# A change to a kernel

A Trainium2 kernel in raw Bass. Each change is traced through the code before it is run; then its result is given, and at the end why.

## The inputs

From the reference program:

~~~python
kernel_name = 'mk_adaln_d2_jaxref_r4_6d61d8'
~~~

The reference program's inputs, by name, type and shape:

~~~text
L0_attn_query: float32 [4, 2048, 256]
L0_attn_Wq: float32 [256, 256]
L0_attn_bq: float32 [256]
L0_attn_Wk: float32 [256, 256]
L0_attn_bk: float32 [256]
L0_attn_Wv: float32 [256, 256]
L0_attn_bv: float32 [256]
L0_attn_Wo: float32 [256, 256]
L0_attn_bo: float32 [256]
L0_attn_proj: float32 [16, 64, 16]
L0_ffn_Wr: float32 [48, 256]
L0_ffn_W1: float32 [48, 4, 256, 256]
L0_ffn_b1: float32 [48, 4, 256]
L0_ffn_W2: float32 [48, 4, 256, 64]
L0_ffn_b2: float32 [48, 4, 64]
L0_c: float32 [4, 256]
L0_wmod: float32 [256, 1536]
L1_attn_A_log: float32 [16, 256]
L1_attn_B: float32 [16, 256]
L1_attn_C: float32 [256, 16]
L1_attn_D: float32 [256]
L1_ffn_W_r: float32 [256, 256]
L1_ffn_W_k: float32 [256, 256]
L1_ffn_W_v: float32 [256, 256]
L1_ffn_mu_r: float32 [256]
L1_ffn_mu_k: float32 [256]
L1_c: float32 [4, 256]
L1_wmod: float32 [256, 1536]
~~~

## The kernel

This version passes the check below. Parts that the changes do not touch are left out, as marked.

~~~python
from contextlib import ExitStack
from itertools import chain, islice
import concourse.bass as bass
from concourse import mybir
F32 = mybir.dt.float32
BF16 = mybir.dt.bfloat16
I32 = mybir.dt.int32
U16 = mybir.dt.uint16
ALU = mybir.AluOpType
ACT = mybir.ActivationFunctionType
AX_X = mybir.AxisListType.X
P = 128
B, N, D = 4, 2048, 256
T = B * N
NT = T // P
TB = N // P
KH = D // P
G = 4
NG = NT // G
BG = TB // G
H, J = 16, 64
DH = D // H
NPAIR = H // 2
VW = DH + 1
EX, S4, M, K4 = 48, 4, 256, 64
CAP = int(1.5 * T / EX)
CT = CAP // P
EG = 8
RADIX = 16
CHUNKS = P // EG
CHUNK = T // CHUNKS
LEVELS = 8
NGROUP = EX // EG
ROW = D + EX
NS = 16
HALF = T // 2
LN_EPS = 1e-05
EPS_FEAT, EPS_DEN = 0.0001, 0.01
# ... lines 39 to 45 left out
        self.sem, self.n = sem, 0
    def up(self):
        self.n += 1
        return self.n
# ... lines 50 to 54 left out
    def sem(self, name, stack=None):
        return (stack or self.stack).enter_context(self.nc.semaphore(name))
    def sems(self, name, n, stack=None):
        return [self.sem(f"{name}{i}", stack) for i in range(n)]
    def sbuf(self, name, shape, dtype=F32, stack=None):
        return (stack or self.stack).enter_context(self.nc.sbuf_tensor(name, shape, dtype))
def view(ap, *dims, at=0):
    return bass.AP(ap.tensor, ap.offset + at, [list(ap.ap[0]), *[list(d) for d in dims]])
# ... lines 63 to 71 left out
    for _ in range(steps):
# ... lines 73 to 75 left out
    for _ in stage:
# ... lines 77 to 79 left out
    c.ident = c.sbuf("ident", [P, P])
# ... lines 81 to 107 left out
    for low, high in runs[:-1]:
# ... lines 109 to 118 left out
        for part in range(n):
# ... lines 120 to 143 left out
        return chain(*[steps("key", g, 8) for g in range(b * BG, (b + 1) * BG)])
# ... lines 145 to 165 left out
def attention(c, a, x, hrow, logits_dram, logit_tops, mod_drams, mods_stored, acc):
    nc = c.nc
    pe, act, dve, pool, sp = nc.tensor, nc.scalar, nc.vector, nc.gpsimd, nc.sync
    ps = c.ps
# ... lines 170 to 173 left out
    with ExitStack() as st:
        used = []
        def sem(name):
            used.append(c.sem(name, st))
            return used[-1]
        def sems(name, n):
            return [sem(f"{name}{i}") for i in range(n)]
        def sb(name, shape, dtype=F32):
            return c.sbuf(name, shape, dtype, stack=st)
# ... lines 183 to 210 left out
        def tb(name, shape):
            return c.sbuf(name, shape, stack=tmp)
# ... lines 213 to 429 left out
        for name, part, i in order:
# ... lines 431 to 447 left out
        def work(step, n=0):
            return WORK[(first_use[step] + n) % 2]
        def work_emptied(step, n=0):
# ... lines 451 to 941 left out
# ... lines 942 to 948 stand in the diff
def experts(c, a, logits_dram, logit_tops, hrow, acc, idx_dram, conv, kernel_dram):
    nc = c.nc
    pe, act, dve, pool, sp = nc.tensor, nc.scalar, nc.vector, nc.gpsimd, nc.sync
    W1, b1, W2, b2 = (a[f"L0_ffn_{n}"] for n in ("W1", "b1", "W2", "b2"))
    ps = c.ps
    SK = S4 * KH
    PW = RADIX * EG
    NW, NX = 3, 6
    MC = D // 4
    CH = CONV_CH
    I16 = mybir.dt.int16
    TURN, SEL, HID, LIST, OUT, BACK = 0, 1, (2, 3, 4), 5, 6, 7
    with ExitStack() as st:
        used = []
        def sem(name):
            used.append(c.sem(name, st))
            return used[-1]
        def sems(name, n):
            return [sem(f"{name}{i}") for i in range(n)]
        def sb(name, shape, dtype=F32):
            return c.sbuf(name, shape, dtype, stack=st)
# ... lines 970 to 978 left out
        idx = sb("token_index", [P, 2, EG, CT], I32)
        b1T = sb("b1_columns", [P, 3 * P])
        b2T = sb("b2_columns", [P, KH, EX])
# ... lines 982 to 988 stand in the diff
        at_yT = at_y + 3 * CT * D
# ... lines 990 to 996 stand in the diff
        expert_logits = sb("expert_logits", [P, NGROUP, CHUNK])
        ew = sb("expert_exp", [P, NGROUP, CHUNK])
        kh, kl, k2 = sb("key_high", [P, 2, CHUNK], I16), sb("key_low", [P, 2, CHUNK], U16), sb("key_rest", [P, 2, CHUNK], U16)
        cuts, moved, counts = sb("cuts", [P, 2, 3]), sb("cuts_moved", [P, 2, 3]), sb("counts", [P, 2, 3])
        passed, col = sb("cuts_passed", [P, 2]), sb("columns", [P, 8])
# ... lines 1002 to 1005 left out
        top_diag = sb("top_diagonal", [EX, EX])
        nrep = sb("minus_tops", [P, EX])
        rz = sb("inverse_sums", [P, EX])
# ... lines 1009 to 1018 stand in the diff
        rest16 = sb("rest16", [P, CHUNK], U16)
        rank, slot = sb("rank", [P, CHUNK]), sb("slot", [P, CHUNK])
        other = sb("other", [P, CHUNK])
# ... lines 1022 to 1024 left out
        a4, b4, c4 = sb("a_log_by_state", [P, MC]), sb("b_by_state", [P, MC]), sb("c_by_state", [P, MC])
        minus_b4 = sb("minus_b_by_state", [P, MC])
        steps = sb("steps", [P, P + 1])
# ... lines 1028 to 1041 stand in the diff
        xg_turned, xgT_ready, hidden_mm, h_ready, out_mm = (sem(n) for n in ("xg_turned", "xgT_ready", "hidden_mm", "h_ready", "expert_mm"))
# ... lines 1043 to 1045 left out
        cut_ready, counted_d, counted_a, count_summed = sem("cut_ready"), sem("counted_dve"), sem("counted_act"), sem("count_summed")
        rows_counted, rows_summed, slot_ready, slot_turned = sem("rows_counted"), sem("rows_summed"), sem("slot_ready"), sem("slot_turned")
# ... lines 1048 to 1054 stand in the diff
            return 16 * CT * (e // 2 + 1)
        def cut(g, n):
# ... lines 1057 to 1078 stand in the diff
            pool.wait_ge(step.sem, step.up())
            for sign, edge in ((-1, 0), (1, CHUNKS - 1)):
                for table, inner in ((expert_of[:, :], []), (rows_of[:, :, :], [[0, CHUNKS]])):
                    m = pool.affine_select(out=table, in_=table, compare_op=ALU.is_ge, fill=0.0, base=edge,
# ... lines 1083 to 1096 stand in the diff
            pool.iota(tile_no[:, :, :], [[1, NT], [0, EG]], base=0, channel_multiplier=0, allow_small_or_imprecise_dtypes=True)
            pool.iota(token_no[:, :], [[1, 1]], base=0, channel_multiplier=1, allow_small_or_imprecise_dtypes=True)
            for buf in (a4, b4, c4):
# ... lines 1100 to 1105 left out
            pool.wait_ge(step.sem, step.up())
            pool.affine_select(out=quarter[:, :], in_=quarter[:, :], compare_op=ALU.is_ge, fill=0.0,
                               base=0, pattern=[[-32, 4]], channel_multiplier=1).then_inc(step.sem, 1)
            pool.wait_ge(step.sem, step.up())
            pool.affine_select(out=quarter[:, :], in_=quarter[:, :], compare_op=ALU.is_ge, fill=0.0,
                               base=31, pattern=[[32, 4]], channel_multiplier=-1).then_inc(conv_made, 1)
            pool.memset(own[:, :], 0.0).then_inc(pool_made, 1)
            for h in range(RADIX):
# ... lines 1114 to 1125 stand in the diff
                        pool.wait_ge(conv_signs, 3)
# ... lines 1127 to 1150 stand in the diff
                    pool.wait_ge(y_ready, e - NX + 1)
                for k in range(CT):
# ... lines 1153 to 1155 left out
            def scatter(e):
# ... lines 1157 to 1159 left out
                for t in range(CT):
                    pool.indirect_dma_start(
                        out=acc, out_offset=bass.IndirectOffsetOnAxis(idx[:, e // EG % 2, e % EG, t:t + 1], 0),
                        in_=y[:, e % 3, t, :], in_offset=None, compute_op=ALU.add).then_inc(scattered[e % 2], 16)
            pool.wait_ge(st_weights, 16)
            for e in range(3):
                fetch(e)
# ... lines 1167 to 1172 stand in the diff
            for g in range(NGROUP):
                sp.dma_start(expert_logits[:, g, :], logits_dram[g * EG:(g + 1) * EG, :].rearrange("e (k n) -> (e k) n", n=CHUNK)).then_inc(ld_logits[g], 16)
            sp.wait_ge(conv_made, 1)
            with nc.allow_non_contiguous_dma(reason="four thousand words"):
                for g in range(4):
                    sp.dma_start(a4[32 * g:32 * g + NS, :], a["L1_attn_A_log"][:, g * MC:(g + 1) * MC]).then_inc(ld_conv, 16)
                    sp.dma_start(b4[32 * g:32 * g + NS, :], a["L1_attn_B"][:, g * MC:(g + 1) * MC]).then_inc(ld_conv, 16)
                    sp.dma_start(c4[32 * g:32 * g + NS, :], a["L1_attn_C"][g * MC:(g + 1) * MC, :].rearrange("m s -> s m")).then_inc(ld_conv, 16)
            sp.dma_start(d4[:, :], a["L1_attn_D"].rearrange("(g m) -> g m", g=4)).then_inc(ld_conv, 16)
            sp.dma_start(into[:, :, :], everyone(a["L1_attn_A_log"])).then_inc(ld_conv, 16)
            sp.dma_start(b1n, b1.rearrange("e s (k m) -> (e s k) m", m=P).rearrange("(i p) m -> p i m", p=P)).then_inc(ld_b1, 16)
            sp.dma_start(b2n, b2.rearrange("e s k -> e (s k)")).then_inc(ld_b2, 16)
            sp.dma_start(kernel_dram.rearrange("(k p) n -> p k n", p=P)[:, :, P:2 * P], zeros[:, :, :]).then_inc(st_zeros, 16)
# ... lines 1186 to 1189 left out
            for e in range(NW):
# ... lines 1191 to 1203 stand in the diff
            def sum_counts(g, n):
                pe.wait_ge(counted_d, cut(g, n) + 1)
                pe.wait_ge(counted_a, cut(g, n) + 1)
# ... lines 1207 to 1212 left out
            def turn_slots(g):
                pe.wait_ge(slot_ready, g + 1)
                if g:
                    pe.wait_ge(masked_ready, g)
                for j in range(4):
                    m = pe.transpose(ps[LIST][:, j * P:j * P + P], slot[:, j * P:j * P + P], c.ident[:, :])
                m.then_inc(slot_turned, 1)
# ... lines 1220 to 1238 stand in the diff
                    pe.wait_ge(exp_stored, g - 2)
                for j in range(4):
                    m = pe.transpose(ps[HID[g % 3]][:, j * P:j * P + P], ew[:, g, j * P:j * P + P], c.ident[:, :])
                m.then_inc(exp_turned, 1)
            def compact(g, piece):
                pe.wait_ge(hot_ready, PIECES * g + piece + 1)
# ... lines 1245 to 1302 left out
            for n in range(CUTS):
                sum_counts(0, n)
                if n == 0:
                    pe.wait_ge(tops_ready, 1)
                    pe.matmul(ps[LIST][:, 0:EX], c.ones[0:EX, :], top_diag[:, :], start=True, stop=True).then_inc(tops_spread, 1)
                sum_counts(1, n)
                if n == 2:
                    pe.wait_ge(row_tops, 1)
                    pe.wait_ge(ld_b1, 16)
                    for i in range(3):
                        pe.transpose(ps[LIST][:, i * P:i * P + P], b1n[:, i, :], c.ident[:, :])
                    pe.wait_ge(ld_b2, 16)
# ... lines 1315 to 1334 stand in the diff
                    turn(e + 1)
# ... lines 1336 to 1341 stand in the diff
                            compact(e // EG + 1, 2 * (e % EG) - 1)
# ... lines 1343 to 1346 left out
                if e < EX:
                    search_step(e, 3 * (e % EG) + 2)
# ... lines 1349 to 1378 stand in the diff
                act.activation(ew[:, g, :], expert_logits[:, g, :], ACT.Exp, bias=nm[:, g:g + 1]).then_inc(exp_ready, 1)
            def by_token(g):
                act.wait_ge(exp_turned, g + 1)
                out = view(w_tok, [EX, 4], [1, EG], [4 * EX, CHUNKS], at=g * EG)
                act.activation(out, ps[HID[g % 3]][:, :].rearrange("p (j e k) -> p j e k", j=4, e=EG), ACT.Copy).then_inc(exp_stored, 1)
            def send_index(g):
# ... lines 1385 to 1390 left out
                with nc.allow_non_contiguous_dma(reason="pairs of words"):
                    act.dma_start(idx[:, g % 2], idx_dram[g].rearrange("e (p k) -> p e k", k=CT)).then_inc(ld_idx, 16)
            def turned(e):
# ... lines 1394 to 1401 stand in the diff
                    count(search(e), n)
            for n in range(CUTS):
                count(0, n)
# ... lines 1405 to 1416 stand in the diff
                if e + 1 < EX:
# ... lines 1418 to 1420 left out
                for n in range(SK // 2):
# ... lines 1422 to 1424 left out
                    for i in (2 * n, 2 * n + 1):
                        m = act.activation(hT[:, e % 2, i, :], ps[HID[(4 * e + n) % 3]][:, i % 2 * CAP:(i % 2 + 1) * CAP], ACT.Gelu,
                                           bias=b1T[:, e * SK + i:e * SK + i + 1], scale=1.0)
                    m.then_inc(h_ready, 1)
# ... lines 1429 to 1434 stand in the diff
                m.then_inc(step.sem, 1)
                dve.wait_ge(step.sem, step.up())
            def keys(g):
# ... lines 1438 to 1440 left out
                chain(dve.tensor_tensor(word[:, :], bits, fold[:, :], ALU.bitwise_xor))
                dve.tensor_copy(kh[:, g % 2, :], word[:, :].bitcast(I16)[:, 1::2])
# ... lines 1443 to 1470 stand in the diff
                chain(dve.scalar_tensor_tensor(out=found[:, s, key:key + 1], in0=passed[:, s:s + 1], scalar=-0.5, in1=cuts[:, s, 0:1],
                                               op0=ALU.add, op1=ALU.add))
                if key == 0:
                    dve.tensor_scalar(k2[:, s, :], kh[:, s, :], found[:, s, 0:1], 65535.0, ALU.is_gt, ALU.mult)
# ... lines 1475 to 1481 stand in the diff
                dve.tensor_scalar(above[:, :], k2[:, s, :], low, None, ALU.is_gt)
                chain(dve.tensor_scalar(eqh[:, :], kh[:, s, :], high, None, ALU.is_equal))
                dve.scalar_tensor_tensor(out=gt[:, :], in0=kh[:, s, :], scalar=high, in1=above[:, :], op0=ALU.is_gt, op1=ALU.max)
                chain(dve.scalar_tensor_tensor(out=eq[:, :], in0=k2[:, s, :], scalar=low, in1=eqh[:, :], op0=ALU.is_equal, op1=ALU.mult))
                dve.scalar_tensor_tensor(out=other[:, :], in0=eq[:, :], scalar=512.0, in1=gt[:, :], op0=ALU.mult, op1=ALU.add,
                                         accum_out=cl(ROWT)).then_inc(rows_counted, 1)
# ... lines 1488 to 1512 left out
            def exp_rows(g):
# ... lines 1514 to 1518 left out
                chain(dve.scalar_tensor_tensor(out=other[:, :], in0=slot[:, :], scalar=CAP - 0.5, in1=rank[:, :], op0=ALU.is_lt, op1=ALU.mult,
                                               accum_out=cl(ZROW)))
                dve.tensor_scalar(zb[:, :], expert_of[:, :], cl(ZROW), None, ALU.mult).then_inc(z_rows, 1)
            def exp_sums(g):
                dve.wait_ge(z_summed, g + 1)
                dve.reciprocal(rz[:, g * EG:(g + 1) * EG], ps[SEL][:, 16:16 + EG]).then_inc(step.sem, 1)
                step.up()
            def onehots(g, piece, part):
# ... lines 1527 to 1529 left out
                low = hot_lo[:, s, :, 1, :]
# ... lines 1531 to 1568 left out
            def weigh(e):
# ... lines 1570 to 1572 left out
                for t in range(CT):
# ... lines 1574 to 1579 stand in the diff
                    return
# ... lines 1581 to 1596 left out
            for g in range(2):
                keys(g)
                count(g, 0)
                if g == 0:
                    chain(dve.tensor_reduce(col[0:EX, TOP:TOP + 1], logit_tops[:, :], AX_X, ALU.max))
                    dve.tensor_scalar(top_diag[:, :], c.ident[0:EX, 0:EX], col[0:EX, TOP:TOP + 1], -1.0, ALU.mult, ALU.mult).then_inc(tops_ready, 1)
            for n in range(1, CUTS + 1):
                for g in range(2):
# ... lines 1605 to 1607 left out
                    if n == 1 and g == 1:
                        dve.wait_ge(tops_spread, 1)
                        chain(dve.tensor_copy(nrep[:, :], ps[LIST][:, 0:EX]))
                        for i in range(NGROUP):
# ... lines 1612 to 1625 stand in the diff
                        dve.tensor_copy(b1T[:, :], ps[LIST][:, 0:3 * P]).then_inc(b1_ready, 1)
# ... lines 1627 to 1634 left out
            exp_sums(0)
            chosen(1)
            slots(1)
            digits(1)
            exp_rows(1)
            exp_sums(1)
            for e in range(EX + 2):
                n = 3 * (e % EG)
                hot = (e // EG + 1, 2 * (e % EG)) if e // EG + 1 < NGROUP and e % EG < 4 else None
                search_step(e, n)
                if hot:
                    onehots(*hot, 0)
                    onehots(*hot, 1)
                search_step(e, n + 1)
                if e % EG == 4 and e // EG + 1 < NGROUP:
                    spread(e // EG + 1)
                if hot:
# ... lines 1652 to 1656 left out
                if hot:
                    onehots(hot[0], hot[1] + 1, 0)
# ... lines 1659 to 1664 stand in the diff
        pool_program()
# ... lines 1666 to 1670 left out
def mixer(c, x_all, acc, kernel_dram, conv, mod_dram):
    nc = c.nc
    pe, act, dve, pool, sp = nc.tensor, nc.scalar, nc.vector, nc.gpsimd, nc.sync
    ps = c.ps
    MC = D // 4
    acc_t = acc.rearrange("(n p) d -> p n d", p=P)
    mod0, mod1 = mod_dram
    with ExitStack() as st:
        used = []
        def sem(name):
            used.append(c.sem(name, st))
            return used[-1]
        def sems(name, n):
            return [sem(f"{name}{i}") for i in range(n)]
        def sb(name, shape, dtype=F32):
            return c.sbuf(name, shape, dtype, stack=st)
        NA = 4
        CH = 8
        NR = 4
        NQ = MC // CH
        ld_gate, ld_scale, ld_acc, ld_taps = sems("ld_mix_gate", B), sems("ld_mix_scale", B), sems("ld_mix_acc", NG), sems("ld_taps", NR)
# ... lines 1692 to 1697 stand in the diff
        with ExitStack() as tmp:
            def tb(name, shape, dtype=F32):
                return c.sbuf(name, shape, dtype, stack=tmp)
            gb_row, ca_row, sa_row = (tb(f"mix_{n}", [P, B, D]) for n in ("gb", "ca", "sa"))
            at = tb("mix_normal", [P, NA, G, D])
            U = 2 * G
# ... lines 1704 to 1710 stand in the diff
                for g in range(NG):
# ... lines 1712 to 1715 left out
                    if g % BG == 0:
# ... lines 1717 to 1722 stand in the diff
                for u in range(-1, NU + 1):
                    for g in (2 * u + 2, 2 * u + 3):
                        if g < NG:
# ... lines 1726 to 1728 left out
                            pool.tensor_tensor(tiles, tiles, view(gb_row[:, g // BG, :], [0, G], [1, D]), ALU.mult).then_inc(gated, 1)
                    if 0 <= u < NU:
                        pool.wait_ge(aggr, u + 1)
                        pool.tensor_tensor(rs[:, u % 2, 1, :], rs[:, u % 2, 0, :], minus_half[:, :], ALU.pow).then_inc(c.pool_step.sem, 1)
                        pool.wait_ge(c.pool_step.sem, c.pool_step.up())
# ... lines 1734 to 1740 left out
            def act_norm():
                for g in range(NG):
# ... lines 1743 to 1751 left out
                    for t in range(G):
                        m = act.activation(at[:, g % NA, t, :], x_all[:, g * G + t, :], ACT.Identity, bias=rs[:, u % 2, 2, at0 + t:at0 + t + 1],
                                           scale=rs[:, u % 2, 1, at0 + t:at0 + t + 1])
                    m.then_inc(normal, 1)
                act.wait_ge(h3_done, 1)
            def dve_norm():
                step = c.dve_step
                def chain(m):
                    m.then_inc(step.sem, 1)
                    dve.wait_ge(step.sem, step.up())
                def shift(g):
                    m = dve.tensor_tensor(view(h3[:, :, :], [1, G], [NT, D], at=g * G), at[:, g % NA], bank_row(g // BG, 1), ALU.add)
                    m.then_inc(h3_part if g < NG - 1 else h3_done, 1)
                for u in range(NU + 1):
                    if u < NU:
# ... lines 1767 to 1777 left out
                        dve.tensor_scalar(rs[:, u % 2, 0, :], mv[:, u % 2, :, 1], LN_EPS, None, ALU.add).then_inc(aggr, 1)
                    if u:
# ... lines 1780 to 1785 left out
                        dve.wait_ge(half_scaled, u)
# ... lines 1787 to 1792 stand in the diff
        taps = sb("toeplitz_reversed", [P, NR, CH, P])
        backward = sb("conv_out", [P, 2, CH // 2, P])
# ... lines 1795 to 1800 left out
# ... lines 1801 to 1806 stand in the diff
                src = bass.AP(kernel_dram.tensor, channel(n) * 2 * P, [[1, P], [2 * P, CH], [1, P]])
                sp.dma_start(taps[:, n % NR], src).then_inc(ld_taps[n % NR], 16)
        def pe_program():
# ... lines 1810 to 1820 left out
            def convolve(n):
                q, g = divmod(n, 4)
                bank, ch = ps[out_bank(n)], channel(n)
# ... lines 1824 to 1826 left out
                for i in range(CH):
                    half, cols = slice(i % 2 * NT, i % 2 * NT + NT), slice(i // 2 * P, i // 2 * P + P)
                    pe.matmul(bank[half, cols], h3[:, ch + i, :], taps[:, n % NR, i, :], start=(i < 2), stop=False, skip_group_check=True)
                pe.wait_ge(state_ready, q + 1)
                for i in range(CH):
                    half, cols = slice(i % 2 * NT, i % 2 * NT + NT), slice(i // 2 * P, i // 2 * P + P)
# ... lines 1833 to 1835 left out
            def turned(n):
                bank = ps[turn_bank(n)]
# ... lines 1838 to 1867 left out
                dve.tensor_copy(decay[:, s], view(conv["tile_power"][:, q * CH:q * CH + CH], [1, CH], [0, NT])).then_inc(step.sem, 1)
# ... lines 1869 to 1889 left out
def channel_mix(c, a, x_all, out, mod1):
    nc = c.nc
    pe, act, dve, pool, sp = nc.tensor, nc.scalar, nc.vector, nc.gpsimd, nc.sync
    ps = c.ps
    out_t = out.rearrange("b (n p) d -> p (b n) d", p=P)
    with ExitStack() as st:
        def sem(name):
            return c.sem(name, st)
        def sb(name, shape, dtype=F32):
            return c.sbuf(name, shape, dtype, stack=st)
# ... lines 1900 to 1983 left out
        def act_program():
# ... lines 1985 to 1991 left out
            for name, g in order():
                s, b = g % 2, g * G // TB
                if name == "turned":
# ... lines 1995 to 2001 left out
                    for k in range(KH):
                        act.wait_ge(xn_turned, 2 * g + k + 1)
                        act.activation(hT[:, s, k, 1:513], ps[k][:, :], ACT.Identity, bias=sb_col[:, k, b:b + 1],
                                       scale=cb_col[:, k, b:b + 1]).then_inc(hT_ready, 1)
# ... lines 2006 to 2099 left out
def build(nc, a, out):
    with ExitStack() as stack:
        c = Core(nc, stack)
        c.ps = [stack.enter_context(nc.psum_tensor(f"ps{i}", [P, 512], F32)) for i in range(8)]
# ... lines 2104 to 2108 left out
        kernel_dram = nc.dram_tensor("kernel_dram", (D, 2 * P), F32).ap()
        mods_stored = c.sems("mod_stored", 2)
        constants(c)
        lists = ExitStack()
        logit_tops = lists.enter_context(nc.sbuf_tensor("logit_tops", [EX, NG], F32, side="right"))
# ... lines 2114 to 2120 stand in the diff
        mixer(c, x_all, acc, kernel_dram, conv, mod_dram)
# ... lines 2122 to 2144 left out
~~~

## The check

Each version is built for the chip and then run in the instruction-level simulator with its race detector on. The run must end, and the outputs must be finite and agree with the reference within bounds. A version can fail by a data race, a semaphore race, a deadlock, NaN or inf, wrong values, a read of memory that it has not written, or a refusal by the build. The simulator fills memory that was never written with NaN and refuses most reads of bytes that still belong to an earlier tile.

## Change 1, to the kernel above

~~~diff
--- before.py
+++ after.py
@@ -942,7 +942,7 @@
         end_stage(c, used)
 CONV_CH = 8
 CONV_Q = D // 4 // CONV_CH
-CONV_PARTS = 5 + 2 * (CONV_Q + 3) + 1
+CONV_FROM = EX - 3 - 4 - CONV_Q
 CUTS = 2 * LEVELS
 HOT = 8
 PIECES = NT // HOT
@@ -982,7 +982,7 @@
         w1 = sb("w1", [P, NW, SK, M])
         w2 = sb("w2", [P, NW, SK, K4])
         xg = sb("gathered", [P, NX, CT, ROW])
-        late = sb("late", [P, max(MC * P, 2 * SK * CAP + 3 * CT * D + 4 * KH * CAP)])
+        late = sb("late", [P, 2 * SK * CAP + 3 * CT * D + 4 * KH * CAP])
         hT = late[:, 0:2 * SK * CAP].rearrange("p (s i n) -> p s i n", s=2, i=SK)
         at_y = 2 * SK * CAP
         y = late[:, at_y:at_y + 3 * CT * D].rearrange("p (s t d) -> p s t d", s=3, t=CT)
@@ -990,7 +990,6 @@
         yT = late[:, at_yT:at_yT + 2 * KH * CAP].rearrange("p (s k n) -> p s k n", s=2, k=KH)
         at_xgT = at_yT + 2 * KH * CAP
         xgT = late[:, at_xgT:at_xgT + 2 * KH * CAP].rearrange("p (s k n) -> p s k n", s=2, k=KH)
-        taps = late[0:4, 0:MC * P].rearrange("p (m l) -> p m l", m=MC)
         w_tok = xg[:, :, :, :].rearrange("p a b r -> p (a b r)")[:, 0:NT * EX].rearrange("p (n e) -> p n e", e=EX)
         b1n = hot_lo[:, 0].rearrange("p a w n -> p (a w n)").bitcast(F32)[:, 0:3 * P].rearrange("p (i m) -> p i m", i=3)
         b2n = hot_lo[0:EX, 1].rearrange("p a w n -> p (a w n)").bitcast(F32)[:, 0:D]
@@ -1009,10 +1008,10 @@
         zb = sb("row_sum_of_expert", [P, EG])
         expert_of = sb("expert_of_row", [P, EG])
         rows_of, rows_before = sb("rows_of_expert", [P, EG, CHUNKS]), sb("rows_before", [P, EG, CHUNKS])
-        level_step, level_move = sb("level_step", [P, LEVELS, 3]), sb("level_move", [P, LEVELS, 3])
-        first_cuts, wanted = sb("first_cuts", [P, 2, 3]), sb("wanted", [P, 3])
+        level_step, level_move = sb("level_step", [P, 2, LEVELS, 3]), sb("level_move", [P, 2, LEVELS, 3])
+        first_cuts, wanted = sb("first_cuts", [P, 2, 2, 3]), sb("wanted", [P, 2, 3])
         junk3, junk8 = sb("junk3", [P, 3]), sb("junk8", [P, NGROUP, EG])
-        junk_d, junk_a = sb("junk_dve", [P, 2, 2, CHUNK], BF16), sb("junk_act", [P, 2, CHUNK], BF16)
+        junk_d, junk_a = sb("junk_dve", [P, 2, 2, CHUNK], BF16), sb("junk_act", [P, 2, 2, CHUNK], BF16)
         word, fold = sb("key_word", [P, CHUNK], I32), sb("key_fold", [P, CHUNK], I32)
         above, eqh = sb("above", [P, CHUNK], BF16), sb("equal_high", [P, CHUNK], BF16)
         gt, eq = sb("greater", [P, CHUNK], BF16), sb("equal", [P, CHUNK], BF16)
@@ -1028,14 +1027,12 @@
         back = sb("steps_back", [P, 1])
         odd = sb("odd", [P, 1], I32)
         back_sign = sb("back_sign", [P, 1])
-        quarter = sb("quarter", [P, 4])
-        d4 = sb("d_by_quarter", [4, MC])
         zeros = sb("tap_zeros", [P, 2, P])
-        into, outof, tile_power = conv["into"], conv["outof"], conv["tile_power"]
+        into, outof, tile_power, quarter, d4 = (conv[n] for n in ("into", "outof", "tile_power", "quarter", "d_by_quarter"))
         ld_w1, ld_w2, gathered, scattered = sems("ld_w1_", NW), sems("ld_w2_", NW), sems("gathered", NX), sems("scattered", 2)
         ld_b2, ld_b1, ld_idx, st_idx, ld_conv, ld_logits = (
             sem("ld_b2"), sem("ld_b1"), sem("ld_idx"), sem("st_idx"), sem("ld_conv"), sems("ld_logits", NGROUP))
-        st_zeros, st_taps, st_weights = sem("st_tap_zeros"), sem("st_taps"), sem("st_weights")
+        st_zeros, st_weights = sem("st_tap_zeros"), sem("st_weights")
         tables_made = sem("tables_made")
         pool_made, b1_turned, b1_ready = sem("expert_masks"), sem("b1_turned"), sem("b1_ready")
         hot_ready, compacted, masked_ready, index_ready = (sem(n) for n in ("hot_ready", "compacted", "masked_ready", "index_ready"))
@@ -1048,7 +1045,6 @@
         z_rows, z_summed = sem("z_rows"), sem("z_summed")
         conv_made, conv_signs, into_exp, exponents, powers, signed_powers = (
             sem(n) for n in ("conv_made", "conv_signs", "into_exp", "exponents", "powers", "signed_powers"))
-        states_summed, taps_copied, taps_ready = sem("states_summed"), sem("taps_copied"), sem("taps_ready")
         def cl(i):
             return col[:, i:i + 1]
         def scatters(e):
@@ -1057,22 +1053,28 @@
             return 2 * n + g if g < 2 else CUTS * g + n
         def count_bank(g):
             return ps[TURN] if g == 1 else ps[SEL]
+        def on_act(g):
+            return 2 if g == 0 else 1
         def chs_of(q):
             return slice(q * CH, q * CH + CH)
-        def conv_part(part):
-            return ("into", part - 1, 0) if part < 5 else ("octet", (part - 5) // 2, (part - 5) % 2)
-        def conv_parts(n):
-            return range(2 * n, 2 * n + 2) if n < 5 else range(n + 5, n + 6)
-        CONV_REST = range(CUTS + 5, CONV_PARTS)
+        def conv_part(e):
+            part = e - CONV_FROM
+            if 0 <= part < 4:
+                return "into", part
+            if 4 <= part < 4 + CONV_Q:
+                return "octet", part - 4
+            return None, None
         def search(e):
             return e // EG + 2 if e < EG * (NGROUP - 2) else None
         def pool_program():
             step = c.pool_step
             top = 4.0 ** (LEVELS - 1)
-            for key in range(2):
-                low = (0.5 * 4.0 ** LEVELS + 0.5, 0.5)[key]
-                for j in range(3):
-                    m = pool.memset(first_cuts[:, key, j:j + 1], (top - low, 2 * top - low, low - 3 * top)[j])
+            for two in range(2):
+                for key in range(2):
+                    low = (0.5 * 4.0 ** LEVELS + 0.5, 0.5)[key]
+                    for j in range(3):
+                        by_act = j >= 2 - two
+                        m = pool.memset(first_cuts[:, two, key, j:j + 1], (low - (j + 1) * top) if by_act else (j + 1) * top - low)
             m.then_inc(tables_made, 1)
             pool.memset(expert_of[:, :], 1.0)
             pool.memset(rows_of[:, :, :], 1.0).then_inc(step.sem, 1)
@@ -1083,14 +1085,18 @@
                                            pattern=[[sign * CHUNKS, EG], *inner], channel_multiplier=-sign)
                 m.then_inc(step.sem, 1)
                 pool.wait_ge(step.sem, step.up())
-            for level in range(LEVELS):
-                q, less = 4.0 ** (LEVELS - 1 - level), 0.75 * 4.0 ** (LEVELS - 1 - level)
-                pool.memset(level_step[:, level, 0:2], q)
-                pool.memset(level_step[:, level, 2:3], -q)
-                for j in range(3):
-                    pool.memset(level_move[:, level, j:j + 1], (-less, -2 * less, 3 * less)[j])
-            pool.memset(wanted[:, 0:2], CAP - 0.5)
-            pool.memset(wanted[:, 2:3], 2.0 * CAP - T - 0.5)
+            for two in range(2):
+                split = 2 - two
+                for level in range(LEVELS):
+                    q, less = 4.0 ** (LEVELS - 1 - level), 0.75 * 4.0 ** (LEVELS - 1 - level)
+                    pool.memset(level_step[:, two, level, 0:split], q)
+                    pool.memset(level_step[:, two, level, split:3], -q)
+                    pool.memset(level_move[:, two, level, 1:2], 2 * less if split == 1 else -2 * less)
+                    if two:
+                        pool.memset(level_move[:, :, level, 0], -less)
+                        pool.memset(level_move[:, :, level, 2], 3 * less)
+                pool.memset(wanted[:, two, 0:split], CAP - 0.5)
+                pool.memset(wanted[:, two, split:3], 2.0 * CAP - T - 0.5)
             pool.affine_select(out=rows_before[:, :, :], in_=rows_of[:, :, :], compare_op=ALU.is_ge, fill=0.0, base=-1,
                                pattern=[[CHUNKS, EG], [1, CHUNKS]], channel_multiplier=-1).then_inc(tables_made, 1)
             pool.iota(digit[:, :, :], [[1, RADIX], [0, EG]], base=0, channel_multiplier=0, allow_small_or_imprecise_dtypes=True)
@@ -1114,12 +1120,8 @@
                 pool.wait_ge(pool_made, h + 1)
                 pool.affine_select(out=own[:, :], in_=own[:, :], compare_op=ALU.not_equal, fill=1.0,
                                    base=-EG * h, pattern=[[-1, EG]], channel_multiplier=1).then_inc(pool_made, 1)
-            for part in range(1, CONV_PARTS):
-                if part == CONV_PARTS - 1:
-                    pool.wait_ge(taps_copied, CONV_Q)
-                    pool.tensor_tensor(taps[:, :, P - 1], taps[:, :, P - 1], d4[:, :], ALU.add).then_inc(taps_ready, 1)
-                    continue
-                kind, q, half = conv_part(part)
+            def conv_steps(e):
+                kind, q = conv_part(e - 1)
                 if kind == "into":
                     if q == 0:
                         pool.wait_ge(ld_conv, 16 * 14)
@@ -1127,24 +1129,23 @@
                         pool.tensor_tensor(b4[:, :], b4[:, :], c4[:, :], ALU.mult).then_inc(step.sem, 1)
                         pool.wait_ge(step.sem, step.up())
                         pool.tensor_scalar(minus_b4[:, :], b4[:, :], -1.0, None, ALU.mult).then_inc(step.sem, 1)
-                        bc = step.up()
+                        pool.wait_ge(step.sem, step.up())
                     piece = into[:, 4 * q:4 * q + 4, :]
                     pool.wait_ge(into_exp, q + 1)
                     pool.tensor_scalar(piece, piece, back_sign[:, 0:1], None, ALU.mult)
-                elif half == 0 and q < CONV_Q:
+                elif kind == "octet":
+                    chs = chs_of(q)
+                    pw = outof[:, chs, :]
+                    pool.wait_ge(powers, q + 1)
+                    pool.tensor_scalar(tile_power[:, chs], pw[:, :, 0], 1.0, None, ALU.mult).then_inc(step.sem, 1)
+                    pool.wait_ge(step.sem, step.up())
+                    pool.tensor_tensor(pw[:, :, 0::2], pw[:, :, 0::2], view(b4[:, chs], [1, CH], [0, P // 2 + 1]), ALU.mult)
+                    pool.tensor_tensor(pw[:, :, 1::2], pw[:, :, 1::2], view(minus_b4[:, chs], [1, CH], [0, P // 2]), ALU.mult)
+                kind, q = conv_part(e)
+                if kind == "octet":
                     chs = chs_of(q)
                     pool.tensor_tensor(outof[:, chs, :], view(a4[:, chs], [1, CH], [0, P + 1]),
                                        view(steps[:, :], [0, CH], [1, P + 1]), ALU.mult).then_inc(exponents, 1)
-                elif half == 1 and 1 <= q < CONV_Q + 1:
-                    chs = chs_of(q - 1)
-                    pw = outof[:, chs, :]
-                    pool.wait_ge(powers, q)
-                    pool.wait_ge(step.sem, bc)
-                    pool.tensor_scalar(tile_power[:, chs], pw[:, :, 0], 1.0, None, ALU.mult).then_inc(step.sem, 1)
-                    pool.wait_ge(step.sem, step.up())
-                    pool.tensor_tensor(pw[:, :, 0::2], pw[:, :, 0::2], view(b4[:, chs], [1, CH], [0, P // 2 + 1]), ALU.mult)
-                    pool.tensor_tensor(pw[:, :, 1::2], pw[:, :, 1::2], view(minus_b4[:, chs], [1, CH], [0, P // 2]),
-                                       ALU.mult).then_inc(signed_powers, 1)
             def fetch(e):
                 pool.wait_ge(ld_idx, 16 * (e // EG + 1))
                 if e >= NX:
@@ -1167,6 +1168,7 @@
             for e in range(EX + 2):
                 if e + 3 < EX:
                     fetch(e + 3)
+                conv_steps(e)
                 if e >= 2:
                     scatter(e - 2)
         def sp_program():
@@ -1191,13 +1193,10 @@
                 weights(e)
             sp.wait_ge(exp_stored, NGROUP)
             sp.dma_start(hrow.rearrange("(n p) d -> p n d", p=P)[:, :, D:ROW], w_tok).then_inc(st_weights, 16)
-            sp.wait_ge(taps_ready, 1)
-            sp.dma_start(kernel_dram.rearrange("(g m) n -> g m n", g=4)[:, :, 0:P], taps).then_inc(st_taps, 16)
             for e in range(NW, EX):
                 sp.wait_ge(out_mm, e - NW + 1)
                 weights(e)
             sp.wait_ge(st_zeros, 16)
-            sp.wait_ge(st_taps, 16)
             for e in (EX - 2, EX - 1):
                 sp.wait_ge(scattered[e % 2], scatters(e))
         def pe_program():
@@ -1220,19 +1219,6 @@
             def sum_exp(g):
                 pe.wait_ge(z_rows, g + 1)
                 pe.matmul(ps[SEL][:, 16:16 + EG], c.ones[:, :], zb[:, :], start=True, stop=True).then_inc(z_summed, 1)
-            def conv_steps(part):
-                if not 5 <= part < CONV_PARTS - 1:
-                    return
-                _, q, half = conv_part(part)
-                if 2 <= q < CONV_Q + 2:
-                    at = (q - 2) * CH + 4 * half
-                    if half == 0:
-                        pe.wait_ge(signed_powers, q - 1)
-                        if q >= 3:
-                            pe.wait_ge(taps_copied, q - 2)
-                    m = pe.matmul(ps[(OUT, BACK)[half]][0:4, :], quarter[:, :], outof[:, at:at + 4, 1:P + 1], start=True, stop=True)
-                    if half:
-                        m.then_inc(states_summed, 1)
             def turn_exp(g):
                 pe.wait_ge(exp_ready, g + 1)
                 if g >= 3:
@@ -1315,20 +1301,16 @@
                     for k in range(KH):
                         m = pe.transpose(ps[LIST][:, 3 * P + k * EX:3 * P + (k + 1) * EX], b2n[:, k * P:(k + 1) * P], c.ident[0:EX, 0:EX])
                     m.then_inc(b1_turned, 1)
-                if 3 <= n < 3 + NGROUP:
-                    turn_exp(n - 3)
-                for part in conv_parts(n):
-                    conv_steps(part)
             sum_rows(0)
+            for g in range(3):
+                turn_exp(g)
             turn_slots(0)
+            for g in range(3, NGROUP):
+                turn_exp(g)
             for piece in range(PIECES):
                 compact(0, piece)
-                if piece < len(CONV_REST):
-                    conv_steps(CONV_REST[piece])
             sum_exp(0)
             sum_rows(1)
-            turn_slots(1)
-            sum_exp(1)
             turn(0)
             for e in range(EX + 2):
                 if e + 1 < EX:
@@ -1336,6 +1318,10 @@
                 if e < EX:
                     for j in range(SK):
                         hidden(e, j)
+                        if e == 0 and j == 1:
+                            turn_slots(1)
+                        if e == 0 and j == 5:
+                            sum_exp(1)
                         if j in (2, 6):
                             search_step(e, 3 * (e % EG) + j // 4)
                         if j == 4 and e // EG + 1 < NGROUP and 1 <= e % EG <= 4:
@@ -1349,30 +1335,24 @@
                 if e // EG + 1 < NGROUP and e % EG < 4:
                     compact(e // EG + 1, 2 * (e % EG))
         def act_program():
-            def conv_steps(part):
-                if not 1 <= part < CONV_PARTS - 1:
-                    return
-                kind, q, half = conv_part(part)
+            def conv_steps(e):
+                kind, q = conv_part(e)
                 if kind == "into":
                     if q == 0:
                         act.wait_ge(ld_conv, 16 * 14)
                         act.wait_ge(conv_made, 1)
                     piece = into[:, 4 * q:4 * q + 4, :]
                     act.activation(piece, piece, ACT.Exp, scale=back[:, 0:1]).then_inc(into_exp, 1)
-                elif half == 0 and q >= 3:
-                    act.wait_ge(states_summed, q - 2)
-                    for i in range(2):
-                        at = (q - 3) * CH + 4 * i
-                        m = act.activation(taps[:, at:at + 4, :], ps[(OUT, BACK)[i]][0:4, :].rearrange("g (m l) -> g m l", m=4), ACT.Copy)
-                    m.then_inc(taps_copied, 1)
-                elif half == 1 and q < CONV_Q:
+                elif kind == "octet":
                     chs = chs_of(q)
                     act.wait_ge(exponents, q + 1)
                     act.activation(outof[:, chs, :], outof[:, chs, :], ACT.Exp).then_inc(powers, 1)
             def count(g, n):
                 act.wait_ge(cut_ready, cut(g, n) + 1)
-                act.activation(junk_a[:, g % 2, :], (kh, k2)[n // LEVELS][:, g % 2, :], ACT.Sign, bias=cuts[:, g % 2, 2:3], scale=1.0,
-                               accum_out=counts[:, g % 2, 2:3]).then_inc(counted_a, 1)
+                for j in range(3 - on_act(g), 3):
+                    m = act.activation(junk_a[:, g % 2, j - 1, :], (kh, k2)[n // LEVELS][:, g % 2, :], ACT.Sign, bias=cuts[:, g % 2, j:j + 1],
+                                       scale=1.0, accum_out=counts[:, g % 2, j:j + 1])
+                m.then_inc(counted_a, 1)
             def exponentials(g):
                 act.wait_ge(row_tops, 1)
                 act.wait_ge(ld_logits[g], 16)
@@ -1394,8 +1374,6 @@
                 act.wait_ge(xg_turned, e + 1)
                 if e >= 2:
                     act.wait_ge(hidden_mm, 4 * (e - 1))
-                elif e == 0:
-                    act.wait_ge(st_taps, 16)
                 act.activation(xgT[:, e % 2].rearrange("p k n -> p (k n)"), ps[TURN][:, 0:2 * CAP], ACT.Copy).then_inc(xgT_ready, 1)
             def search_step(e, n):
                 if search(e) is not None and n < CUTS:
@@ -1405,12 +1383,8 @@
                 count(1, n)
                 if 2 <= n < 2 + NGROUP:
                     exponentials(n - 2)
-                if 4 <= n < 4 + NGROUP:
-                    by_token(n - 4)
-                for part in conv_parts(n):
-                    conv_steps(part)
-            for part in CONV_REST:
-                conv_steps(part)
+            for g in range(NGROUP):
+                by_token(g)
             send_index(0)
             turned(0)
             for e in range(EX):
@@ -1429,6 +1403,7 @@
                 search_step(e, 3 * (e % EG) + 2)
                 if e % EG == 4 and e // EG + 1 < NGROUP:
                     send_index(e // EG + 1)
+                conv_steps(e)
         def dve_program():
             step = c.dve_step
             def chain(m):
@@ -1443,28 +1418,28 @@
                 chain(dve.tensor_copy(kl[:, g % 2, :], word[:, :].bitcast(U16)[:, 0::2]))
                 if g == 0:
                     dve.wait_ge(tables_made, 1)
-                dve.tensor_copy(cuts[:, g % 2, :], first_cuts[:, 0, :]).then_inc(cut_ready, 1)
+                dve.tensor_copy(cuts[:, g % 2, :], first_cuts[:, on_act(g) - 1, 0, :]).then_inc(cut_ready, 1)
             def count(g, n):
                 s = g % 2
                 if g == 0 and n == 0:
                     dve.wait_ge(tables_made, 2)
                 dve.wait_ge(cut_ready, cut(g, n) + 1)
                 key = (kh, k2)[n // LEVELS]
-                for j in range(2):
+                for j in range(3 - on_act(g)):
                     m = dve.tensor_scalar(junk_d[:, s, j, :], key[:, s, :], cuts[:, s, j:j + 1], None, ALU.is_ge, ALU.add,
                                           accum_out=counts[:, s, j:j + 1])
                 m.then_inc(counted_d, 1)
                 if n % LEVELS < LEVELS - 1:
-                    dve.tensor_tensor(moved[:, s, :], cuts[:, s, :], level_move[:, n % LEVELS, :], ALU.add).then_inc(step.sem, 1)
+                    dve.tensor_tensor(moved[:, s, :], cuts[:, s, :], level_move[:, on_act(g) - 1, n % LEVELS, :], ALU.add).then_inc(step.sem, 1)
                     step.up()
             def decide(g, n):
                 s, level = g % 2, n % LEVELS
                 dve.wait_ge(count_summed, cut(g, n) + 1)
                 dve.wait_ge(step.sem, step.n)
-                chain(dve.scalar_tensor_tensor(out=junk3[:, :], in0=count_bank(g)[:, 0:3], scalar=1.0, in1=wanted[:, :],
+                chain(dve.scalar_tensor_tensor(out=junk3[:, :], in0=count_bank(g)[:, 0:3], scalar=1.0, in1=wanted[:, on_act(g) - 1, :],
                                                op0=ALU.mult, op1=ALU.is_ge, accum_out=passed[:, s:s + 1]))
                 if level < LEVELS - 1:
-                    dve.scalar_tensor_tensor(out=cuts[:, s, :], in0=level_step[:, level, :], scalar=passed[:, s:s + 1], in1=moved[:, s, :],
+                    dve.scalar_tensor_tensor(out=cuts[:, s, :], in0=level_step[:, on_act(g) - 1, level, :], scalar=passed[:, s:s + 1], in1=moved[:, s, :],
                                              op0=ALU.mult, op1=ALU.add).then_inc(cut_ready, 1)
                     return
                 key = n // LEVELS
@@ -1475,7 +1450,7 @@
                     chain(dve.scalar_tensor_tensor(out=rest16[:, :], in0=kh[:, s, :], scalar=found[:, s, 0:1], in1=kl[:, s, :],
                                                    op0=ALU.is_equal, op1=ALU.mult))
                     chain(dve.tensor_tensor(k2[:, s, :], k2[:, s, :], rest16[:, :], ALU.add))
-                    dve.tensor_copy(cuts[:, s, :], first_cuts[:, 1, :]).then_inc(cut_ready, 1)
+                    dve.tensor_copy(cuts[:, s, :], first_cuts[:, on_act(g) - 1, 1, :]).then_inc(cut_ready, 1)
             def chosen(g):
                 s = g % 2
                 high, low = found[:, s, 0:1], found[:, s, 1:2]
@@ -1574,6 +1549,13 @@
                     m = dve.tensor_scalar(y[:, e % 3, t, :], ps[BACK][:, t * D:(t + 1) * D], xg[:, e % NX, t, D + e:D + e + 1], rz[:, e:e + 1],
                                           ALU.mult, ALU.mult)
                 m.then_inc(y_ready, 1)
+            def signs():
+                dve.wait_ge(conv_made, 1)
+                dve.tensor_scalar(odd[:, :], odd[:, :], 1, None, ALU.bitwise_and).then_inc(conv_signs, 1)
+                dve.wait_ge(conv_signs, 1)
+                dve.tensor_copy(back_sign[:, :], odd[:, :]).then_inc(conv_signs, 1)
+                dve.wait_ge(conv_signs, 2)
+                dve.tensor_scalar(back_sign[:, :], back_sign[:, :], -2.0, 1.0, ALU.mult, ALU.add).then_inc(conv_signs, 1)
             def search_step(e, n):
                 g = search(e)
                 if g is None:
@@ -1612,14 +1594,6 @@
                             m = dve.scalar_tensor_tensor(out=junk8[:, i, :], in0=expert_of[:, :], scalar=1.0, in1=nrep[:, i * EG:(i + 1) * EG],
                                                          op0=ALU.mult, op1=ALU.mult, accum_out=nm[:, i:i + 1])
                         m.then_inc(row_tops, 1)
-                    if n == 2 and g == 0:
-                        dve.wait_ge(ld_conv, 16 * 14)
-                        dve.wait_ge(conv_made, 1)
-                        dve.tensor_scalar(odd[:, :], odd[:, :], 1, None, ALU.bitwise_and).then_inc(conv_signs, 1)
-                        dve.wait_ge(conv_signs, 1)
-                        dve.tensor_copy(back_sign[:, :], odd[:, :]).then_inc(conv_signs, 1)
-                        dve.wait_ge(conv_signs, 2)
-                        dve.tensor_scalar(back_sign[:, :], back_sign[:, :], -2.0, 1.0, ALU.mult, ALU.add).then_inc(conv_signs, 1)
                     if n == 4 and g == 0:
                         dve.wait_ge(b1_turned, 1)
                         dve.tensor_copy(b2T[:, :, :].rearrange("p k e -> p (k e)"), ps[LIST][:, 3 * P:3 * P + KH * EX])
@@ -1659,6 +1633,8 @@
                     onehots(hot[0], hot[1] + 1, 1)
                 if 1 <= e <= EX:
                     add_bias(e - 1)
+                if e == CONV_FROM:
+                    signs()
                 if hot:
                     onehots(hot[0], hot[1] + 1, 2)
                     onehots(hot[0], hot[1] + 1, 3)
@@ -1692,6 +1668,7 @@
         gated, aggr, rows_kept, shifts, normal, half_scaled, h3_part = (
             sem(n) for n in ("gated", "mix_aggr", "mix_rows_kept", "mix_shifts", "mix_normal", "half_scaled", "h3_part"))
         h3_done, cleared = sem("h3_done"), sem("banks_cleared")
+        taps_summed, taps_copied, st_taps = sem("taps_summed"), sem("taps_copied"), sems("st_taps", 2)
         states_mm, scanned, state_ready, conv_mm, conv_out, conv_turned, conv_added = (
             sem(n) for n in ("states_mm", "scanned", "state_ready", "conv_mm", "conv_out", "conv_turned", "conv_added"))
         h3 = sb("h3_by_channel", [P, D, NT])
@@ -1704,7 +1681,9 @@
             NU = NT // U
             st_, mv, rs = tb("mix_stats", [P, U, 6]), tb("mix_mean_var", [P, 2, U, 2]), tb("mix_rstd", [P, 2, 3, U])
             minus_half = tb("mix_minus_half", [P, U])
+            new_taps = tb("new_taps", [4, 2, CH, P])
             ROWS = 2
+            TAPS = (6, 7)
             def bank_row(b, kind):
                 return view(ps[ROWS + b][:, kind * D:kind * D + D], [0, G], [1, D])
             def sp_norm():
@@ -1717,6 +1696,25 @@
                         sp.dma_start(ca_row[:, b, :], everyone(mod1[b, CA, :])).then_inc(ld_scale[b], 16)
                         sp.dma_start(sa_row[:, b, :], everyone(mod1[b, SA, :])).then_inc(ld_scale[b], 16)
                 sp.wait_ge(h3_done, 1)
+            def pe_taps():
+                for n in range(2 * NQ):
+                    bank = ps[TAPS[n % 2]]
+                    if n >= 2:
+                        pe.wait_ge(taps_copied, n - 1)
+                    pe.matmul(bank[0:4, :], conv["quarter"][:, :], conv["outof"][:, 4 * n:4 * n + 4, 1:P + 1], start=True, stop=False,
+                              skip_group_check=True)
+                    pe.matmul(bank[0:4, P - 1::P], c.ident[0:4, 0:4], conv["d_by_quarter"][:, 4 * n:4 * n + 4], start=False, stop=True,
+                              skip_group_check=True).then_inc(taps_summed, 1)
+            def act_taps():
+                for q in range(NQ):
+                    if q >= 2:
+                        act.wait_ge(st_taps[q % 2], 16 * (q // 2))
+                    for half in range(2):
+                        act.wait_ge(taps_summed, 2 * q + half + 1)
+                        act.activation(new_taps[:, q % 2, 4 * half:4 * half + 4, :], ps[TAPS[half]][0:4, :].rearrange("g (m l) -> g m l", m=4),
+                                       ACT.Copy).then_inc(taps_copied, 1)
+                    act.wait_ge(taps_copied, 2 * q + 2)
+                    act.dma_start(kernel_dram.rearrange("(g m) n -> g m n", g=4)[:, q * CH:(q + 1) * CH, 0:P], new_taps[:, q % 2]).then_inc(st_taps[q % 2], 16)
             def pool_norm():
                 pool.memset(minus_half[:, :], -0.5).then_inc(c.pool_step.sem, 1)
                 pool.wait_ge(c.pool_step.sem, c.pool_step.up())
@@ -1787,6 +1785,8 @@
                         shift(2 * u - 1)
             sp_norm()
             pool_norm()
+            pe_taps()
+            act_taps()
             act_norm()
             dve_norm()
         decay = sb("tile_decay", [P, 2, CH, NT])
@@ -1801,6 +1801,8 @@
         def turn_bank(n):
             return 5 + n % 3
         def sp_program():
+            for s in range(2):
+                sp.wait_ge(st_taps[s], 16 * (NQ // 2))
             for n in range(4 * NQ):
                 if n >= NR:
                     sp.wait_ge(conv_mm, n - NR + 1)
@@ -2114,7 +2116,8 @@
         attention(c, a, a["L0_attn_query"], hrow, logits_dram, logit_tops, mod_dram, mods_stored, acc)
         keep = stack.enter_context(ExitStack())
         conv = {name: c.sbuf(name, shape, stack=keep) for name, shape in (
-            ("into", [P, NS, D]), ("outof", [P, D // 4, P + 1]), ("tile_power", [P, D // 4]))}
+            ("into", [P, NS, D]), ("outof", [P, D // 4, P + 1]), ("tile_power", [P, D // 4]),
+            ("quarter", [P, 4]), ("d_by_quarter", [4, D // 4]))}
         experts(c, a, logits_dram, logit_tops, hrow, acc, idx_dram, conv, kernel_dram)
         lists.close()
         x_all = stack.enter_context(nc.sbuf_tensor("x_all", [P, NT, D], F32, side="right"))
~~~

### Trace

Step 1, inventory in diff order.
- Constants: CONV_PARTS becomes CONV_FROM = 48-3-4-8 = 33.
- `late` shrinks from 8192 to 7680 words; the `taps` alias goes.
- Tables `level_step`, `level_move`, `first_cuts`, `wanted` gain an axis of two; `junk_a` doubles.
- `quarter` and `d4` move to `conv`; st_taps, states_summed, taps_copied, taps_ready leave `experts`.
- Helpers: `on_act`, new `conv_part`.
- Pool: table fills; `conv_steps(e)` inside the expert loop.
- SP: tap store and its waits go.
- PE: conv steps go; `turn_exp` moves after `sum_rows(0)`; `turn_slots(1)` and `sum_exp(1)` move into e = 0 at j = 1 and j = 5.
- ACT: `count` takes one or two cuts; `by_token` moves after the cuts; conv steps close each expert; the st_taps wait goes.
- DVE: `count`, `decide`, `keys` index by `on_act(g) - 1`; `signs()` at e = 33.
- Mixer: `pe_taps`, `act_taps`, banks 6 and 7, `new_taps`, two st_taps semaphores, SP waits of 64.

Step 2, space. `late` gives back 512 words = 2048 bytes; `junk_a` adds 2*512*2 = 2048 bytes. The tables add about 150 bytes. No total can be formed, and growth is small.

Step 3, tables. For two = 1 the split is 1. `first_cuts` is top-low, low-2top, low-3top; `level_step` is q, -q, -q; `level_move` is -less, +2less, +3less. An ACT cut is the negated threshold, so each sign is right. For two = 0 the old values return: top-low, 2top-low, low-3top; -less, -2less, 3less. `wanted` for ACT is 2*256-8192-0.5, which fits a sum of signs; the half in `low` prevents a zero. The first inc on tables_made stays on the last memset of `first_cuts`.

Step 4, who writes each count? g = 0: DVE range(1) writes counts 0, ACT writes 1 and 2 with junk slots 0 and 1. Other g: DVE writes 0 and 1, ACT writes 2 with junk slot 1. PE waits for both `counted_d` and `counted_a`, and the next cut follows `count_summed`, so a rewrite is ordered. ACT's first activation carries no inc, but its queue is strict FIFO and the second one does.

Step 5, conv pipeline. Pool at e = 34 waits into_exp 1 from ACT at e = 33, and conv_signs 3 from DVE at e = 33. Pool at e = 37 finishes into 3 and issues exponents 1; ACT at e = 37 issues powers 1; pool at e = 38 consumes it. Octet 7 is exponents at e = 44, ACT at 44, pool at 45, inside range(50). Can the later scatter starve DVE? At pool e = 38 scatter(35) is done, while y has three slots, so weigh(36) and weigh(37) need only scatters 33 and 34. No cycle. The removed `ld_conv` wait in DVE guarded nothing that `signs` reads; pool and ACT still wait 16 * 14.

Step 6, `turn_exp` and `by_token`. ACT makes exponentials at n = 2..7. PE turns 0..2, then `turn_slots(0)`, then 3..5 wait exp_stored 1..3. ACT's `by_token(0)` needs only exp_turned 1. Hidden work reuses the HID banks after `turned(0)`, which follows all `by_token` calls on ACT. This progresses.

Step 7, the move of `sum_exp(1)`. The old PE order was `sum_rows(1)`, `turn_slots(1)`, `sum_exp(1)`, `turn(0)`, loop. Now z_summed reaches 2 only at e = 0 after `hidden(0, 5)`. Who waits for it? DVE, unchanged: `exp_rows(1)`, `exp_sums(1)`, then `for e in range(EX + 2)` beginning with `search_step(e, n)`. `exp_sums(1)` does `dve.wait_ge(z_summed, g + 1)`, value 2. So DVE does not enter its expert loop before PE passes j = 5.

Step 8, does PE need anything from that DVE loop before j = 5? At j = 2 PE runs `search_step(e, 3 * (e % EG) + j // 4)`, which is (0, 0). search(0) = 0 // 8 + 2 = 2, not None. The body of PE's `search_step` is left out; ACT's counterpart calls `count(search(e), n)` for n < CUTS, and the PE routine for that role is `sum_counts`. `sum_counts(2, 0)` waits `counted_d` >= cut(2, 0)+1 = 16*2+0+1 = 33.

Step 9, what is counted_d then? DVE printed counts are g = 0 and 1 with 16 cuts each, giving 32. The 33rd comes from `count(2, 0)`, which needs `keys(2)`; the printed preamble keys only `range(2)`, so group 2 begins in DVE's `search_step(0, 0)`, behind `exp_sums(1)`. `counted_a` is stuck similarly: ACT waits cut_ready 33, issued by `keys(2)`.

Step 10, is there an escape? PE is one in-order program; j = 2 precedes j = 5. PE holds at j = 2 for counted_d 33; DVE holds at `exp_sums(1)` for z_summed 2; z_summed 2 lies behind PE's j = 2. That is a closed cycle on every schedule. `turn_slots(1)` at j = 1 is fine: `slots(1)` lies before `exp_sums(1)`. A PE search step lagging by one cut would open the cycle, but the naming and ACT's form speak against it.

Step 11, mixer. Each tap bank gets a [4, 512] matmul with start, then four columns 127, 255, 383, 511 accumulate d; their bits are set, so they add. Copies are gated by taps_summed and taps_copied. st_taps reaches 64 per slot, as SP waits. Banks 6 and 7 are apart from row banks 2..5. One question stays open: `new_taps` is in `tmp`, and only SP waits for its last stores; whether a later buffer covers those bytes depends on lines left out. It would be met after the experts stage anyway.

Step 12, weighing. The tables, the counts and the conv pipeline hold. The certain fault, if PE's search step sums the same cut, is the wait cycle between PE at e = 0, j = 2 and DVE at `exp_sums(1)`, met in the first expert and before the possible mixer race. The forecast is a deadlock.

Verdict before the run: it deadlocks (chance of passing: 17 in 100).

### Result

The version was refused by the build.

~~~text
AssertionError: ran out of SBUF while allocating tensor new_taps (dt.float32[4, 2, 8, 128]); need 8192B, have 480B (base=163328, top=163808)
  line 2124, in build: mixer(c, x_all, acc, kernel_dram, conv, mod_dram)
  line 1684, in mixer: new_taps = tb("new_taps", [4, 2, CH, P])
  line 1677, in tb: return c.sbuf(name, shape, dtype, stack=tmp)
  line 60, in sbuf: return (stack or self.stack).enter_context(self.nc.sbuf_tensor(name, shape, dtype))
~~~

## Trying a fix

The trace's step 11 saw `new_taps` in `tmp`, not its size. The message asks 8192 B per partition, 2*8*128*4, where 163808 - 163328 leaves 480 B; the added `tb("new_taps", ...)` sets it off. A repair can supply two 4096 B slots without new space. A slot of `at` is G*D*4 = 4096 B and idle once `h3_done` is raised, which `act_norm` awaits last. So `new_taps` can view slots 0 and 1, with `act_taps` called after `act_norm`. After `tmp`, `decay` takes 4096 B and `taps` the next 16384, likely covering precisely those two slots, and SP writes `taps` only after both `st_taps` waits. Separately, steps 7 to 10 name a wait cycle this refusal hides: `sum_exp(1)` must precede PE's first `search_step`, so it moves to j == 2, above that call.

~~~diff
--- before.py
+++ after.py
@@ -1321,5 +1321,5 @@
                         if e == 0 and j == 1:
                             turn_slots(1)
-                        if e == 0 and j == 5:
+                        if e == 0 and j == 2:
                             sum_exp(1)
                         if j in (2, 6):
@@ -1682,5 +1682,5 @@
             st_, mv, rs = tb("mix_stats", [P, U, 6]), tb("mix_mean_var", [P, 2, U, 2]), tb("mix_rstd", [P, 2, 3, U])
             minus_half = tb("mix_minus_half", [P, U])
-            new_taps = tb("new_taps", [4, 2, CH, P])
+            new_taps = at[0:4, 0:2, :, :].rearrange("g s t d -> g (s t d)").rearrange("g (s m l) -> g s m l", s=2, m=CH)
             ROWS = 2
             TAPS = (6, 7)
@@ -1787,6 +1787,6 @@
             pool_norm()
             pe_taps()
+            act_norm()
             act_taps()
-            act_norm()
             dve_norm()
         decay = sb("tile_decay", [P, 2, CH, NT])
~~~

The view adds no bytes, so the temporary buffers fit again. ACT enters the taps only after the last shift has read `at`, and PE merely waits on `taps_copied` meanwhile. With `sum_exp(1)` ahead of `search_step`, DVE can reach its expert loop. Open risks are the buffers after `tmp`, whose total rests on left-out lines, and a left-out clearing of bank 6 or 7 that now meets the later tap copies. A pass is somewhat more likely than not. Chance of passing: 66 in 100.

The patched version passed the check.

The pass confirms that the stage fits and that the late tap copies race with nothing in the check; it was not run on a chip. The patch cures the shortage; in ACT's program order `act_taps` now follows `act_norm` instead of preceding it. "precisely those two slots" is false: 16384 B also span `ca_row` and `sa_row`. Also, "must precede" guesses at left-out lines: the j == 2 hunk was never run alone, and a later `exp_sums(1)` might open the cycle too.

## Why change 1 failed

The deciding rule is SBUF capacity: the Trainium skill's SBUF page gives about 208 KiB usable per partition. A tile on four partitions still reserves its bytes on all 128.

Printed shapes live at that line, in bytes per partition, are `h3` and `x_all` 131072, the row buffers 12288, `at` 16384, `conv` 49936, `ident` 512 and the small ones 544. That is 210736, so at most about 2,100 B could remain.

Before the change, `taps` was a view of `late` in `experts`, and `mixer` allocated no staging for taps.

The fix's first hunk, which moves `sum_exp(1)`, follows another rule: two in-order engines must not each wait for a signal that the other issues later. No run showed that cycle.

On a chip. The build refuses this version, so no program exists and nothing reaches a chip.

The trace in hindsight. Step 2 went wrong: "No total can be formed, and growth is small." It weighed only `experts`; step 11 visited `new_taps` but asked only about its lifetime, never its size. The shapes printed in `mixer` and `build`, with `ident`, already leave too little. Step 2 also put the tables at about 150 bytes; they grow by 96 + 96 + 24 + 12 = 228.

The cycle of steps 7 to 10 was never run, since the build stopped first, and it rests partly on the body of PE's `search_step`, which is not printed. The patched version puts `sum_exp(1)` ahead of that call, so its pass does not tell whether the cycle was real. Even if real, it ranked after a refusal in allocation, so step 12's forecast of a deadlock was wrong.

The open question of step 11 was no part of the refusal. In the patched version the staged words still lie in the `tmp` region, and the run found no race there.

To carry over. When a change adds a buffer to a stage that already holds large tensors, add up that stage's printed shapes in bytes per partition against about 208 KiB, counting a four-partition tile at its full free size. Do this for each stage that gains an allocation, not only for the stage that most of the diff touches.
